# A change to a kernel

A Trainium2 kernel in raw Bass. Each change is traced through the code before it is run; then its result is given, and at the end why.

## The inputs

The reference program's inputs, by name, type and shape:

~~~text
x: float32 [4, 256, 128]
ctx_1024: float32 [4, 512, 128]
L0_attn_W_dq: float32 [64, 128]
L0_attn_W_uq: float32 [128, 64]
L0_attn_W_dkv: float32 [64, 128]
L0_attn_W_uk: float32 [128, 64]
L0_attn_W_uv: float32 [128, 64]
L0_attn_W_o: float32 [128, 128]
L0_xattn_Wq: float32 [128, 128]
L0_xattn_Wkv: float32 [128, 256]
L0_xattn_Wout: float32 [128, 128]
L0_xattn_bout: float32 [128]
L0_ffn_Win: float32 [128, 64]
L0_ffn_bin_: float32 [64]
L0_ffn_W1: float32 [64, 16]
L0_ffn_b1: float32 [64, 16]
L0_ffn_W2: float32 [64, 16]
L0_ffn_b2: float32 [64]
L0_ffn_Wout: float32 [64, 128]
L0_ffn_bout: float32 [128]
~~~

## The kernel

This version passes the check below. Parts that the changes do not touch are left out, as marked.

~~~python
import concourse.bass as bass
from concourse import mybir
from contextlib import ExitStack
F32 = mybir.dt.float32
F32R = mybir.dt.float32r
BF16 = mybir.dt.bfloat16
ALU = mybir.AluOpType
ACT = mybir.ActivationFunctionType
AX = mybir.AxisListType
B, T, C = 4, 256, 128
MEM = 512
NH, HS = 16, 8
KVL = QL = 64
NG, HG = 4, 4
P = 128
QT = T // P
# ... lines 17 to 22 stand in the diff
NEG = -3.0e38
BANK = 512
FM, FH = 64, 16
FG = FM * FH // P
# ... lines 27 to 42 stand in the diff
    own = [("own", 0, 4, 0), ("own", 0, 2, 1), ("own", 2, 2, 1)]
    if kind(t) == 1:
        return own
    return [("mem", j, 1, qt) for j in range(HG) for qt in range(QT)] + own
def exp_banks(t):
    nk = (2 if kind(t) == 1 else KEYS2 // P)
    return [(kt, h, 2, 0) for kt in range(nk - 1) for h in (0, 2)] + [(nk - 1, 0, 4, P)]
def key_tiles(t):
    return 2 if kind(t) == 1 else KEYS2 // P
# ... lines 52 to 54 left out
def schedule():
    todo, out, done = [], [], set()
    slot, count = [0], [0]
    def later(delay, *stage):
        count[0] += 1
        todo.append((slot[0] + delay, count[0], stage))
    def emit(*stage):
        out.append(stage)
        done.add(stage)
        what, n = stage[0], stage[1]
# ... lines 65 to 92 left out
        elif what == "mlp_in":
            for i in range(FG // 2):
                later(3 + i, "hidden", n, i)
        elif what == "hidden" and stage[2] == FG // 2 - 1:
            later(2, "mlp_mid", n)
        elif what == "mlp_mid":
            later(2, "mlp_out", n)
# ... lines 100 to 102 left out
            if not ready:
                return
            todo.remove(ready[0])
            emit(*ready[0][2])
# ... lines 107 to 112 stand in the diff
    while maxima or exps:
        slot[0] += 1
        if exps:
            t, j = exps[0]
            if j or (t in shifted and slot[0] >= shifted[t] + LAG):
                exps.pop(0)
                banks = exp_banks(t)
                emit("exp", t, j)
                kt = banks[j][0]
                if j == len(banks) - 1 or banks[j + 1][0] != kt:
                    later(PV_DELAY, "pv", t, kt)
                    if kt == key_tiles(t) - 1:
                        later(PV_DELAY, "drain", t)
# ... lines 126 to 135 left out
def decoder_layer(nc, x_rows, xT, ctxT, w64, wa, wb, sel, biases, out):
    ctx = ExitStack()
    with ctx:
        def sb(name, shape, dt=F32):
            return ctx.enter_context(nc.sbuf_tensor(name, shape, dt))
        def sem(name):
            return ctx.enter_context(nc.semaphore(name))
        plan = schedule()
# ... lines 144 to 149 left out
        sel_r = sb("sel_r", [P, FG * P], F32R)
# ... lines 151 to 156 left out
        minus_half = sb("minus_half", [P, QT])
        fold = sb("fold", [P, 4, P])
        w1 = sb("w1", [P, 3, P])
        x_sb = sb("x_sb", [P, B * QT, C])
        xT_sb = sb("xT_sb", [P, B * T])
        ctxT_sb = sb("ctxT_sb", [P, B * MEM])
        ks1 = sb("ks1", [P, NG, B * T], F32R)
        ks2 = sb("ks2", [P, 2, NG, KEYS2], F32R)
        qm = sb("qm", [P, QBUFS, NH, T], F32R)
        sel_f = sb("sel_f", [P, FG * P])
        split_q = sb("split_q", [P, 2, T], F32R)
        split_k = sb("split_k", [P, 2, T], F32R)
        v1 = sb("v1", [P, B * QT, NH, HS + 1])
        v2 = sb("v2", [P, B, KEYS2 // P, NH, HS + 1])
# ... lines 171 to 178 stand in the diff
        res = sb("res", [P, QT, C])
        stats = sb("stats", [P, QT, 6])
        moments = sb("moments", [P, QT, 2])
        vpe = sb("vpe", [P, QT])
        rstd = sb("rstd", [P, QT])
        x1 = sb("x1", [P, B, QT, C])
        x1b = sb("x1b", [P, B, QT, C])
# ... lines 186 to 204 stand in the diff
        sbank = [bank(i) for i in range(SBANKS)]
        tbank = [bank(SBANKS + i) for i in range(TBANKS)]
        obank = [bank(SBANKS + TBANKS + i) for i in range(OBANKS)]
# ... lines 208 to 216 stand in the diff
        pro_ready = sem("pro_ready")
# ... lines 218 to 232 stand in the diff
        var_ready, rstd_ready, x1_ready, x1b_ready, x2_ready, x2b_ready, x3_ready = (
            sem(n) for n in ("var_ready", "rstd_ready", "x1_ready", "x1b_ready", "x2_ready", "x2b_ready", "x3_ready"))
        split_hi = sem("split_hi")
# ... lines 236 to 242 stand in the diff
        pv_no = {s: n for n, s in enumerate(s for s in plan if s[0] == "pv")}
        ln_no = {s: n for n, s in enumerate(s for s in plan if s[0] in ("ln1", "wo", "mlp_out"))}
        causal_no = {s: n for n, s in enumerate(s for s in plan if s[0] == "pv" and kind(s[1]) == 2 and diagonal(s[1], s[2]) is not None)}
        hi_no = {s: n for n, s in enumerate(s for s in plan if s[0] == "proj" and s[2] in "qk")}
        def last_exp(t, kt):
            return 1 + max(exp_no[("exp", t, j)] for j, bk in enumerate(exp_banks(t)) if bk[0] == kt)
        def unit_pvs(u):
            return 1 + max(n for p, n in pv_no.items() if p[1] // NG == u)
# ... lines 251 to 310 stand in the diff
                    sp.wait_ge(freed, use + 1)
                    if what == "q":
                        put(scr_q2[b], split_q[:, :, :].bitcast(F32), Q_SLOTS, spread_q[b])
                    else:
                        put(scr_k2[b], split_k[:, :, :].bitcast(F32), K_SLOTS, spread_k[b])
                elif s[0] == "load_q":
# ... lines 317 to 325 stand in the diff
                    sp.wait_ge(pv_done, unit_pvs(B + b - 2))
# ... lines 327 to 333 stand in the diff
                    sp.wait_ge(x3_ready, b + 1)
                    sp.dma_start(out[b].rearrange("(n p) c -> p n c", p=P), x3[:, b % 2, :, :]).then_inc(stored[b], 16)
            for b in range(B):
# ... lines 337 to 359 stand in the diff
                if s[0] == "pv" and s in causal_no:
                    t, kt = s[1], s[2]
                    d = diagonal(t, kt)
                    pool.wait_ge(exp_done, last_exp(t, kt))
                    tile = probs[:, pv_no[s] % PRING, :, d * P:(d + 1) * P]
                    nc.gpsimd.affine_select(out=tile, in_=tile, compare_op=ALU.is_ge, fill=0.0, base=0,
                                            pattern=[[0, HG], [1, P]], channel_multiplier=-1).then_inc(causal_done, 1)
                elif s in ln_no:
# ... lines 368 to 374 left out
                    if s[0] == "ln1":
                        pool.wait_ge(x1_ready, b + 1)
                        for i in range(QT):
                            last = nc.gpsimd.tensor_add(x1b[:, b, i, :], x1[:, b, i, :], bias_sb[:, 0:C])
                        last.then_inc(x1b_ready, 1)
                    elif s[0] == "wo":
                        pool.wait_ge(x2_ready, b + 1)
                        if b:
                            pool.wait_ge(x3_ready, b)
                        for i in range(QT):
                            last = nc.gpsimd.tensor_add(x2b[:, i, :], x2[:, i, :], bias_sb[:, C:2 * C])
# ... lines 386 to 412 stand in the diff
                    ring = pv_no[("pv", t, kt)]
                    act.wait_ge(scoresT_ready, n + 1)
# ... lines 415 to 422 stand in the diff
                elif what == "shift":
                    t = s[1]
                    g, u = t % NG, t // NG
                    m, freed, use = misc(s)
# ... lines 427 to 433 stand in the diff
                    if t >= 2:
                        act.wait_ge(misc_ready, misc_no[("norm", t - 2)] + 1)
                    nc.scalar.activation(headsT[:, t % 2, :], obank[t % OBANKS][:, 0:T], ACT.Copy).then_inc(heads_drained, 1)
                elif what in ("x1T", "yT", "x2T"):
                    b = s[1]
                    m, freed, use = misc(s)
                    act.wait_ge(misc_ready, misc_no[s] + 1)
                    dst = {"x1T": x1T[:, b % 2, :], "yT": yT, "x2T": x2T[:, :]}[what]
                    nc.scalar.activation(dst, m[:, 0:T], ACT.Copy).then_inc(freed, 1)
                elif what == "proj":
                    b, w = s[1], s[2]
                    m, freed, use = misc(s)
                    act.wait_ge(misc_ready, misc_no[s] + 1)
                    if w == "v":
                        for k in range(QT):
                            last = nc.scalar.activation(v2[:, b, MEM // P + k, :, 0:HS],
                                                        m[:, k * P:(k + 1) * P].rearrange("p (h d) -> p h d", h=NH), ACT.Copy)
# ... lines 451 to 457 stand in the diff
                    b, i = s[1], s[2]
                    m, freed, use = misc(s)
                    act.wait_ge(misc_ready, misc_no[s] + 1)
                    if b and i == 0:
                        act.wait_ge(misc_ready, misc_no[("mlp_mid", b - 1)] + 1)
                    for k in range(2):
                        f = 2 * i + k
                        last = nc.scalar.activation(hid[:, f, :], m[:, k * T:(k + 1) * T], ACT.Relu,
                                                    scale=wb_sb[:, WB["w1"] + f:WB["w1"] + f + 1],
# ... lines 467 to 469 left out
        def _(dve):
            steps = [0]
            def link(ins):
# ... lines 473 to 491 stand in the diff
                    for f in range(FG):
                        last = nc.vector.tensor_scalar(w2x[:, f, :], wb_sb[:, WB["place"] + 32 * f:WB["place"] + 32 * f + 32],
                                                       wb_sb[:, WB["w2"] + f:WB["w2"] + f + 1], None, ALU.mult)
# ... lines 495 to 503 stand in the diff
                for i in range(QT):
                    last = nc.vector.bn_stats(stats[:, i, :], res[:, i, :])
                link(last)
                for i in range(QT):
# ... lines 508 to 510 left out
                for i in range(QT):
                    last = nc.vector.tensor_scalar(dst[:, i, :], res[:, i, :], moments[:, i, 0:1], rstd[:, i:i + 1],
                                                   ALU.subtract, ALU.mult)
# ... lines 514 to 520 stand in the diff
                    dve.wait_ge(scores_ready, n + 1)
                    part = {"mem": 0, "own": 1}[src]
                    width = BANK // nh
                    tile = sbank[n % SBANKS].rearrange("p (h k) -> p h k", h=nh)
                    col = qt * HG + j
                    if kind(t) == 1:
                        nc.vector.tensor_reduce(nmax[:, t % 2, col:col + nh], tile, axis=AX.X, op=ALU.max,
                                                negate=True).then_inc(max_done, 1)
# ... lines 529 to 544 stand in the diff
                    m, freed, use = misc(s)
                    dve.wait_ge(misc_ready, misc_no[s] + 1)
                    o = m[:, 0:QT * P].rearrange("p (n r) -> p n r", r=32)
                    link(nc.vector.reciprocal(rsum[:, t % 2, :], o[:, :, HS]))
                    for i in range(QT):
                        dst = y[:, u % 2, i, g * HG * HS:(g + 1) * HG * HS].rearrange("p (j d) -> p j d", j=HG)
                        last = nc.vector.tensor_tensor(dst, o[:, i * HG:(i + 1) * HG, 0:HS],
                                                       rsum[:, t % 2, i * HG:(i + 1) * HG].unsqueeze(2).to_broadcast([P, HG, HS]), ALU.mult)
                    last.then_inc(freed, 1)
                elif what == "ln1":
# ... lines 555 to 560 stand in the diff
                    b, w = s[1], s[2]
                    m, freed, use = misc(s)
                    dve.wait_ge(split_hi, hi_no[s] + 1)
                    sp_ = split_q if w == "q" else split_k
                    nc.vector.tensor_sub(sp_[:, 1, :], m[:, 0:T], sp_[:, 0, :].bitcast(F32)).then_inc(freed, 1)
                elif what == "wo":
                    b = s[1]
                    m, freed, use = misc(s)
                    dve.wait_ge(misc_ready, misc_no[s] + 1)
                    dve.wait_ge(x1b_ready, b + 1)
                    nc.vector.tensor_add(res[:, :, :].rearrange("p n c -> p (n c)"), m[:, 0:QT * C],
                                         x1b[:, b, :, :].rearrange("p n c -> p (n c)")).then_inc(freed, 1)
                    dve.wait_ge(freed, use + 1)
# ... lines 574 to 576 left out
                elif what == "mlp_in":
                    b = s[1]
                    m, freed, use = misc(s)
                    dve.wait_ge(misc_ready, misc_no[s] + 1)
                    nc.vector.tensor_scalar(feat, m[:, 0:T], wb_sb[:, WB["bin"]:WB["bin"] + 1], None,
                                            ALU.add).then_inc(freed, 1)
                    dve.wait_ge(freed, use + 1)
# ... lines 584 to 586 left out
                elif what == "mlp_mid":
                    m, freed, use = misc(s)
                    dve.wait_ge(misc_ready, misc_no[s] + 1)
                    nc.vector.tensor_scalar(midT, m[:, 0:T], wb_sb[:, WB["b2"]:WB["b2"] + 1], None,
                                            ALU.add).then_inc(freed, 1)
                elif what == "mlp_out":
                    b = s[1]
                    m, freed, use = misc(s)
                    dve.wait_ge(misc_ready, misc_no[s] + 1)
# ... lines 596 to 598 left out
                    dve.wait_ge(freed, use + 1)
# ... lines 600 to 603 left out
        def _(pe):
            ident = wa_sb[:, WA["ident"]:WA["ident"] + P]
            def w64c(name):
                return w64_sb[:, W64[name]:W64[name] + P]
            def wbc(name):
                return wb_sb[:, WB[name]:WB[name] + P]
            pe.wait_ge(w64_in, 16)
            pe.wait_ge(wa_in, 16)
            operands = {"Wq": (w64c("dq"), w64c("uqT")), "WqT": (w64c("uqT"), w64c("dq")),
                        "VE": (wa_sb[:, WA["uv"]:WA["uv"] + KVL], wa_sb[:, WA["oT"]:WA["oT"] + P]),
                        "KET": (wa_sb[:, WA["uk"]:WA["uk"] + KVL], fold[:, 0, :]),
                        "Wv": (w64c("dkv"), fold[0:KVL, 2, :]), "Wk": (w64c("dkv"), fold[0:KVL, 1, :])}
            for n, name in enumerate(fold_chain):
# ... lines 617 to 654 stand in the diff
                    pe.wait_ge(freed, use)
# ... lines 656 to 671 stand in the diff
                    if n >= SBANKS:
                        pe.wait_ge(max_done, n - SBANKS + 1)
                    sk = sbank[n % SBANKS]
                    width = BANK // nh
                    def lhs(jj):
                        return qm[0:STACK, u % QBUFS, g * HG + jj, qt * P:(qt + 1) * P]
                    if src == "mem":
                        last = nc.tensor.matmul(sk, lhs(j), ks2[0:STACK, b % 2, g, 0:MEM], start=True, stop=True)
                    else:
                        for k in range(nh):
                            o = sk[:, k * width:(k + 1) * width]
                            if u < B:
                                keys = ks1[0:STACK, g, b * T:b * T + width]
                            else:
                                keys = ks2[0:STACK, b % 2, g, MEM:MEM + width]
                            nc.tensor.matmul(o, lhs(j + k), keys, start=True, stop=False)
                            last = nc.tensor.matmul(o[:, width - P:width], ident_b[:, :], neg[:, :], start=False, stop=True)
                    last.then_inc(scores_ready, 1)
# ... lines 690 to 701 stand in the diff
                    n = exp_no[s]
# ... lines 703 to 711 stand in the diff
                    queries = qm[0:ROWS, u % QBUFS, g * HG + h:g * HG + h + nh, q0:T]
                    if kind(t) == 2 or diagonal(t, kt) is None:
                        nc.tensor.matmul(tbank[n % TBANKS], keys, queries, start=True, stop=True).then_inc(scoresT_ready, 1)
                    else:
                        nc.tensor.matmul(tbank[n % TBANKS], keys, queries, start=True, stop=False)
                        tile = tbank[n % TBANKS].rearrange("p (h q) -> p h q", h=nh)[:, :, 0:P]
                        nc.tensor.matmul(tile, ident_b[:, :], negT[:, 0:nh, :], start=False, stop=True).then_inc(scoresT_ready, 1)
                elif what == "pv":
                    t, kt = s[1], s[2]
                    g, u = t % NG, t // NG
# ... lines 722 to 726 left out
                    if kt == 0 and t >= OBANKS:
                        pe.wait_ge(heads_drained, t - OBANKS + 1)
# ... lines 729 to 734 left out
                elif what == "norm":
# ... lines 736 to 740 left out
                    last.then_inc(misc_ready, 1)
                elif what in ("x1T", "yT", "x2T"):
                    b = s[1]
                    m = open_misc(s)
                    if what == "x1T":
                        pe.wait_ge(x1_ready, b + 1)
                        src = x1[:, b]
                    elif what == "yT":
                        _, freed, use = misc(("norm", NG * (B + b) + NG - 1))
                        pe.wait_ge(freed, use + 1)
                        src = y[:, (B + b) % 2]
                    else:
                        pe.wait_ge(x2_ready, b + 1)
                        src = x2
                    for i in range(QT):
                        last = nc.tensor.transpose(m[:, i * P:(i + 1) * P], src[:, i, :], ident)
                    last.then_inc(misc_ready, 1)
                elif what == "proj":
                    b, w = s[1], s[2]
                    m = open_misc(s)
                    _, freed, use = misc(("x1T", b))
                    pe.wait_ge(freed, use + 1)
# ... lines 763 to 766 left out
                    else:
                        last = nc.tensor.matmul(m[:, 0:T], wbc(w), x1T[:, b % 2, :], start=True, stop=True)
                    last.then_inc(misc_ready, 1)
                elif what == "wo":
                    m = open_misc(s)
                    _, freed, use = misc(("yT", s[1]))
                    pe.wait_ge(freed, use + 1)
                    for i in range(QT):
                        last = nc.tensor.matmul(m[:, i * P:(i + 1) * P], yT[:, i * P:(i + 1) * P], wbc("out"), start=True, stop=True)
                    last.then_inc(misc_ready, 1)
                elif what == "mlp_in":
                    m = open_misc(s)
                    _, freed, use = misc(("x2T", s[1]))
                    pe.wait_ge(freed, use + 1)
                    nc.tensor.matmul(m[:, 0:T], wbc("in2"), x2T[:, :], start=True, stop=True).then_inc(misc_ready, 1)
# ... lines 782 to 787 stand in the diff
                        last = nc.tensor.matmul(m[:, k * T:(k + 1) * T], sel_r[:, f * P:(f + 1) * P], feat_s[:, :], start=True, stop=True)
                    last.then_inc(misc_ready, 1)
                elif what == "mlp_mid":
                    m = open_misc(s)
                    for i in range(FG // 2):
                        _, freed, use = misc(("hidden", s[1], i))
                        pe.wait_ge(freed, use + 1)
# ... lines 795 to 798 left out
                    last.then_inc(misc_ready, 1)
                elif what == "mlp_out":
                    m = open_misc(s)
                    _, freed, use = misc(("mlp_mid", s[1]))
                    pe.wait_ge(freed, use + 1)
                    for i in range(QT):
                        last = nc.tensor.matmul(m[:, i * P:(i + 1) * P], midT[:, i * P:(i + 1) * P], wbc("fout"), start=True, stop=True)
                    last.then_inc(misc_ready, 1)
# ... lines 807 to 813 left out
def kernel(**inputs):
# ... lines 815 to 819 left out
    hidden = np.arange(FM * FH).reshape(FG, P)
    feature = hidden // FH
    sel = (np.arange(P)[:, None, None] % FM == feature[None]).reshape(P, FG * P).astype(f32)
    col = (np.arange(FG)[:, None] // 4) * 8 + (np.arange(P)[None, :] // FH)
    place = (np.arange(32)[None, None, :] == col.T[:, :, None]).reshape(P, FG * 32).astype(f32)
    x, c = a["x"], a["ctx_1024"]
    cols = lambda w: w.reshape(FG, P).T
# ... lines 827 to 846 left out
~~~

## The check

Each version is built for the chip and then run in the instruction-level simulator with its race detector on. The run must end, and the outputs must be finite and agree with the reference within bounds. A version can fail by a data race, a semaphore race, a deadlock, NaN or inf, wrong values, a read of memory that it has not written, or a refusal by the build. The simulator fills memory that was never written with NaN and refuses most reads of bytes that still belong to an earlier tile.

## Change 1, to the kernel above

~~~diff
--- before.py
+++ after.py
@@ -17,6 +17,7 @@
 KEYS2 = MEM + T
 SLOTS = 3
 STACK = HG * SLOTS * HS
+PUTS = 2
 ROWS = STACK + 2
 SCALE = float(HS) ** -0.5
 EPS = 1e-5
@@ -27,16 +28,22 @@
 UNITS = 2 * B
 STEPS = UNITS * NG
 LAG = 9
-PV_DELAY = 3
+LATE_FROM, LATE_EVERY = 2, 3
+SPLIT_JOBS = 10
+PUT_AT = (1, 2, 6, 8, 10, 12, 18, 24)
+PV_DELAY = 4
 AHEAD = 6
 QBUFS = 3
 SBANKS, TBANKS, OBANKS, MBANKS = 3, 2, 1, 2
-PRING = 6
+PRING = 7
 W64 = {"dq": 0, "uqT": 128, "dkv": 256}
 WA = {"uk": 0, "uv": 64, "oT": 128, "ident": 256}
 WB = {"q": 0, "k": 128, "v": 256, "out": 384, "in2": 512, "fout": 640, "bin": 768, "w1": 769, "b1": 777,
       "w2": 785, "b2": 793, "place": 794}
+CHUNKS = [(0, T), (T, T), (2 * T, 2 * T)]
 WB_COLS = 794 + FG * 32
+PROLOGUE = [("q1", 0), ("k1", 0), ("q1", 1), ("k1", 1), ("v1", 0), ("q1", 2), ("k1", 2), ("m", 0), ("v1", 1), ("vm", 0)]
+LATE = [("m", 1), ("vm", 1), ("m", 2), ("vm", 2), ("m", 3), ("vm", 3)]
 def kind(t):
     return 1 if t < B * NG else 2
 def max_banks(t):
@@ -107,6 +114,11 @@
     def loaded(t):
         u = t // NG
         return (u < QBUFS or ("load_q", u) in done) and (u < B or ("load_own", u - B) in done)
+    for i, job in enumerate(LATE):
+        later(LATE_FROM + LATE_EVERY * i, "late", *job)
+    for n in range(2, SPLIT_JOBS):
+        later(PUT_AT[n - 2], "put0", n)
+        later(PUT_AT[n - 2] + 2, "load0", n)
     shifted = {}
     maxima = [(t, i) for t in range(STEPS) for i in range(len(max_banks(t)))]
     exps = [(t, j) for t in range(STEPS) for j in range(len(exp_banks(t)))]
@@ -171,8 +183,8 @@
         probs = sb("probs", [P, PRING, HG, T])
         pmax = sb("pmax", [P, 2, QT * HG, 2])
         nmax = sb("nmax", [P, 2, QT * HG])
-        shift_h = sb("shift_h", [HG, NG, T], F32R)
-        shift_l = sb("shift_l", [HG, NG, T], F32R)
+        nmax_s = sb("nmax_s", [P, 2, QT, 2 * HG])
+        shift_rows = sb("shift_rows", [2 * HG, NG, T], F32R)
         headsT = sb("headsT", [P, 2, T])
         rsum = sb("rsum", [P, 2, QT * HG])
         y = sb("y", [P, 2, QT, C])
@@ -186,19 +198,21 @@
         x1T = sb("x1T", [P, 2, T])
         yT, feat, feat_h, midT = (xT_sb[:, i * T:(i + 1) * T] for i in range(4))
         hid = ctxT_sb[:, :].rearrange("p (f t) -> p f t", f=FG)
-        split0 = [probs[:, n % PRING, :, :].rearrange("p (a h) t -> p a (h t)", a=2) for n in range(8)]
+        split0 = [probs[:, n, :, :].rearrange("p (a h) t -> p a (h t)", a=2) for n in range(PRING)]
+        split0 += [x.rearrange("p b q c -> p (b q c)").rearrange("p (a t) -> p a t", a=2) for x in (x1, x1b)] + split0[:1]
+        SPLITS = PRING + 2
         x2 = sb("x2", [P, QT, C])
         x2b = sb("x2b", [P, QT, C])
         x2T = sb("x2T", [P, T])
         feat_s = sb("feat_s", [P, T], F32R)
         x3 = sb("x3", [P, 2, QT, C])
-        scr_q1 = nc.dram_tensor("scr_q1", [2, NG * HG, SLOTS, HS, 512], F32, kind="Internal").ap()
-        scr_k1 = nc.dram_tensor("scr_k1", [2, NG * HG, SLOTS, HS, 512], F32, kind="Internal").ap()
-        scr_m = nc.dram_tensor("scr_m", [B, NG * HG, SLOTS, HS, MEM], F32, kind="Internal").ap()
-        scr_q2 = nc.dram_tensor("scr_q2", [B, NG * HG, SLOTS, HS, T], F32, kind="Internal").ap()
-        scr_k2 = nc.dram_tensor("scr_k2", [B, NG * HG, SLOTS, HS, T], F32, kind="Internal").ap()
-        K_SLOTS = (0, 0, 1)
-        Q_SLOTS = (0, 1, 0)
+        scr_q1 = nc.dram_tensor("scr_q1", [P, SLOTS, B * T], F32, kind="Internal").ap()
+        scr_k1 = nc.dram_tensor("scr_k1", [P, SLOTS, B * T], F32, kind="Internal").ap()
+        scr_m = nc.dram_tensor("scr_m", [B, P, SLOTS, MEM], F32, kind="Internal").ap()
+        scr_q2 = nc.dram_tensor("scr_q2", [B, P, SLOTS, T], F32, kind="Internal").ap()
+        scr_k2 = nc.dram_tensor("scr_k2", [B, P, SLOTS, T], F32, kind="Internal").ap()
+        Q_SLOTS = (0, 2)
+        K_SLOTS = (1, 0)
         psum = ctx.enter_context(nc.psum_tensor("psum", [P, 8 * BANK], F32))
         def bank(n):
             return psum[:, n * BANK:(n + 1) * BANK]
@@ -208,9 +222,11 @@
         mbank = [bank(SBANKS + TBANKS + OBANKS + i) for i in range(MBANKS)]
         fold_bank = [bank(6), bank(7)]
         w64_in, wa_in, wb_in, sel_in, bias_in = (sem(n) for n in ("w64_in", "wa_in", "wb_in", "sel_in", "bias_in"))
-        x_in, xT_in, ctxT_in = sem("x_in"), sem("xT_in"), sem("ctxT_in")
+        x_in, xT_in, xT_rest_in, ctxT_in = sem("x_in"), sem("xT_in"), sem("xT_rest_in"), sem("ctxT_in")
+        sel_ready = sem("sel_ready")
         consts_ready = sem("consts_ready")
         neg_step = sem("neg_step")
+        ones_ready = sem("ones_ready")
         pool_step, vec_step = sem("pool_step"), sem("vec_step")
         vec_consts = sem("vec_consts")
         q_zeroed = [sem(f"q_zeroed{i}") for i in range(QBUFS)]
@@ -218,15 +234,14 @@
         pro_hi = sem("pro_hi")
         pro_done = [sem(f"pro_done{i}") for i in range(8)]
         folded = sem("folded")
-        spread0 = [sem(f"spread0_{n}") for n in range(8)]
+        spread0 = [sem(f"spread0_{n}") for n in range(10)]
         q_stacked = [sem(f"q_stacked{i}") for i in range(UNITS)]
-        k1_stacked = [sem("k1_stacked0"), sem("k1_stacked1")]
+        k1_stacked = [sem(f"k1_stacked{c}") for c in range(len(CHUNKS))]
         mem_stacked = [sem(f"mem_stacked{b}") for b in range(B)]
         self_stacked = [sem(f"self_stacked{b}") for b in range(B)]
         scores_ready, max_done, nmax_ready = sem("scores_ready"), sem("max_done"), sem("nmax_ready")
         misc_ready = sem("misc_ready")
         misc_freed = [sem("misc_freed0"), sem("misc_freed1")]
-        shift_hi = sem("shift_hi")
         shift_loaded = [sem(f"shift_loaded{g}") for g in range(NG)]
         scoresT_ready, exp_done, causal_done, pv_done = (sem(n) for n in ("scoresT_ready", "exp_done", "causal_done", "pv_done"))
         heads_drained, normed = sem("heads_drained"), sem("normed")
@@ -236,7 +251,7 @@
         hidden_done = sem("hidden_done")
         spread_q, spread_k = [sem(f"spread_q{b}") for b in range(B)], [sem(f"spread_k{b}") for b in range(B)]
         stored = [sem(f"stored{b}") for b in range(B)]
-        misc_users = ("shift", "norm", "x1T", "proj", "yT", "wo", "x2T", "mlp_in", "hidden", "mlp_mid", "mlp_out")
+        misc_users = ("late", "shift", "norm", "x1T", "proj", "yT", "wo", "x2T", "mlp_in", "hidden", "mlp_mid", "mlp_out")
         misc_no = {s: n for n, s in enumerate(s for s in plan if s[0] in misc_users)}
         max_no = {s: n for n, s in enumerate(s for s in plan if s[0] == "max")}
         exp_no = {s: n for n, s in enumerate(s for s in plan if s[0] == "exp")}
@@ -251,60 +266,79 @@
         def misc(s):
             n = misc_no[s]
             return mbank[n % MBANKS], misc_freed[n % MBANKS], n // MBANKS
-        fold_chain = ["Wq", "WqT", "VE", "KET", "Wv", "Wk"]
-        pro = [("q1", 0), ("k1", 0), ("v1", 0), ("m", 0), ("q1", 1), ("k1", 1), ("m", 1), ("v1", 1), ("vm", 0),
-               ("m", 2), ("vm", 1), ("m", 3), ("vm", 2), ("vm", 3)]
-        split_jobs = [s for s in pro if s[0] in ("q1", "k1", "m")]
+        fold_chain = ["WqT", "Wq", "KET", "VE", "Wk", "Wv"]
+        pro = PROLOGUE
+        late = [s[1:] for s in plan if s[0] == "late"]
+        split_jobs = [s for s in pro + late if s[0] in ("q1", "k1", "m")]
+        pro_cols = {s: CHUNKS[s[1]][1] if s[0] in ("q1", "k1") else 512 for s in split_jobs}
         pro_bank = {s: i % (SBANKS + TBANKS) for i, s in enumerate(pro)}
         pro_use = {s: i // (SBANKS + TBANKS) for i, s in enumerate(pro)}
         PRO_LAST = [sum(1 for s in pro if pro_bank[s] == i) for i in range(SBANKS + TBANKS)]
+        def drained(s):
+            if s in pro:
+                return pro_done[pro_bank[s]], pro_use[s] + 1
+            _, freed, use = misc(("late",) + s)
+            return freed, use + 1
         block = ctx.enter_context(nc.Block())
         @block.sync
         def _(sp):
             sp.dma_start(w64_sb[:, :], w64).then_inc(w64_in, 16)
             sp.dma_start(wa_sb[:, :], wa).then_inc(wa_in, 16)
-            sp.dma_start(xT_sb[:, :], xT).then_inc(xT_in, 16)
+            sp.dma_start(xT_sb[:, 0:512], xT[:, 0:512]).then_inc(xT_in, 16)
+            sp.dma_start(xT_sb[:, 512:], xT[:, 512:]).then_inc(xT_rest_in, 16)
             def put(scratch, halves, slots, signal):
-                for s, part in enumerate(slots):
-                    sp.dma_start(scratch[:, s, :, :], halves[:, part, :]).then_inc(signal, 16)
+                both, again = slots
+                sp.dma_start(scratch[:, both:both + 2, :], halves).then_inc(signal, 16)
+                sp.dma_start(scratch[:, again, :], halves[:, 0, :]).then_inc(signal, 16)
             def take_keys(dst, scratch, signal):
-                sp.dma_start(dst.bitcast(F32), scratch.rearrange("(g j) s d t -> (j s d) g t", g=NG)).then_inc(signal, 16)
+                sp.dma_start(dst.bitcast(F32), scratch.rearrange("(g r) s t -> (r s) g t", g=NG)).then_inc(signal, 16)
             def take_queries(u, scratch, t0, signal):
                 dst = qm[:, u % QBUFS, :, :].rearrange("p (g j) t -> p g j t", g=NG)
-                src = scratch.rearrange("(g j) s d t -> j (s d) g t", g=NG)
+                src = scratch.rearrange("(g j d) s t -> j (d s) g t", g=NG, j=HG)
                 rows = SLOTS * HS
                 for j in range(HG):
                     sp.dma_start(dst[j * rows:(j + 1) * rows, :, j, :].bitcast(F32),
                                  src[j, :, :, t0:t0 + T]).then_inc(signal, 16)
+            def put_prologue(n):
+                name, c = s = split_jobs[n]
+                done, value = drained(s)
+                sp.wait_ge(done, value)
+                cols = pro_cols[s]
+                if name == "m":
+                    put(scr_m[c], split0[n], K_SLOTS, spread0[n])
+                else:
+                    t0 = CHUNKS[c][0]
+                    scratch, slots = (scr_q1, Q_SLOTS) if name == "q1" else (scr_k1, K_SLOTS)
+                    put(scratch[:, :, t0:t0 + cols], split0[n][:, :, 0:cols], slots, spread0[n])
             def load_prologue(n):
                 name, c = split_jobs[n]
-                sp.wait_ge(spread0[n], 16 * SLOTS)
+                sp.wait_ge(spread0[n], 16 * PUTS)
                 if name == "k1":
-                    take_keys(ks1[0:STACK, :, 512 * c:512 * (c + 1)], scr_k1[c], k1_stacked[c])
+                    t0, cols = CHUNKS[c]
+                    take_keys(ks1[0:STACK, :, t0:t0 + cols], scr_k1[:, :, t0:t0 + cols], k1_stacked[c])
                 elif name == "m":
                     if c < 2:
                         take_keys(ks2[0:STACK, c, :, 0:MEM], scr_m[c], mem_stacked[c])
                 else:
-                    for u in range(2 * c, min(2 * c + 2, QBUFS)):
-                        sp.wait_ge(q_zeroed[u], 1)
-                        take_queries(u, scr_q1[c], (u % 2) * T, q_stacked[u])
-            for n, s in enumerate(split_jobs):
-                sp.wait_ge(pro_done[pro_bank[s]], pro_use[s] + 1)
-                scratch, slots = {"q1": (scr_q1, Q_SLOTS), "k1": (scr_k1, K_SLOTS), "m": (scr_m, K_SLOTS)}[s[0]]
-                put(scratch[s[1]], split0[n], slots, spread0[n])
-                if n >= 1:
-                    load_prologue(n - 1)
-            load_prologue(len(split_jobs) - 1)
+                    sp.wait_ge(q_zeroed[c], 1)
+                    take_queries(c, scr_q1, c * T, q_stacked[c])
+            put_prologue(0)
+            put_prologue(1)
+            load_prologue(1)
+            load_prologue(0)
             for s in plan:
+                if s[0] == "put0":
+                    put_prologue(s[1])
+                elif s[0] == "load0":
+                    load_prologue(s[1])
                 if s[0] == "shift":
                     t = s[1]
                     g = t % NG
                     _, freed, use = misc(s)
-                    sp.wait_ge(shift_hi, t + 1)
                     sp.wait_ge(freed, use + 1)
-                    for r, part in enumerate((shift_h, shift_l)):
+                    for r in range(2):
                         row = qm[STACK + r:STACK + r + 1, (t // NG) % QBUFS, g * HG:(g + 1) * HG, :]
-                        sp.dma_start(row.bitcast(F32), part[:, g, :].bitcast(F32)).then_inc(shift_loaded[g], 16)
+                        sp.dma_start(row.bitcast(F32), shift_rows[r * HG:(r + 1) * HG, g, :].bitcast(F32)).then_inc(shift_loaded[g], 16)
                 elif s[0] == "spread":
                     b, what = s[1], s[2]
                     _, freed, use = misc(("proj", b, what))
@@ -317,9 +351,9 @@
                     u = s[1]
                     sp.wait_ge(pv_done, unit_pvs(u - QBUFS))
                     if u < B:
-                        take_queries(u, scr_q1[u // 2], (u % 2) * T, q_stacked[u])
+                        take_queries(u, scr_q1, u * T, q_stacked[u])
                     else:
-                        sp.wait_ge(spread_q[u - B], 16 * SLOTS)
+                        sp.wait_ge(spread_q[u - B], 16 * PUTS)
                         take_queries(u, scr_q2[u - B], 0, q_stacked[u])
                 elif s[0] == "load_mem":
                     b = s[1]
@@ -327,7 +361,7 @@
                     take_keys(ks2[0:STACK, b % 2, :, 0:MEM], scr_m[b], mem_stacked[b])
                 elif s[0] == "load_own":
                     b = s[1]
-                    sp.wait_ge(spread_k[b], 16 * SLOTS)
+                    sp.wait_ge(spread_k[b], 16 * PUTS)
                     take_keys(ks2[0:STACK, b % 2, :, MEM:], scr_k2[b], self_stacked[b])
                 elif s[0] == "mlp_out":
                     b = s[1]
@@ -337,23 +371,27 @@
                 sp.wait_ge(stored[b], 16)
         @block.gpsimd
         def _(pool):
-            nc.gpsimd.memset(ks1[STACK:ROWS, :, :].bitcast(F32), 1.0).then_inc(neg_step, 1)
-            nc.gpsimd.memset(ks2[STACK:ROWS, :, :, :].bitcast(F32), 1.0).then_inc(consts_ready, 1)
-            pool.wait_ge(neg_step, 1)
-            pool.wait_ge(consts_ready, 1)
+            nc.gpsimd.memset(qm[:, 0, :, :].bitcast(F32), 0.0).then_inc(q_zeroed[0], 1)
             nc.gpsimd.memset(neg[:, :], 0.0).then_inc(neg_step, 1)
             nc.gpsimd.memset(negT[:, :, :], 0.0).then_inc(neg_step, 1)
-            pool.wait_ge(neg_step, 3)
+            pool.wait_ge(neg_step, 2)
             nc.gpsimd.affine_select(out=negT[:, :, :], in_=negT[:, :, :], compare_op=ALU.is_ge, fill=NEG, base=0,
                                     pattern=[[0, HG], [1, P]], channel_multiplier=-1).then_inc(consts_ready, 1)
             nc.gpsimd.affine_select(out=neg[:, :], in_=neg[:, :], compare_op=ALU.is_ge, fill=NEG, base=0,
                                     pattern=[[-1, P]], channel_multiplier=1).then_inc(consts_ready, 1)
+            nc.gpsimd.memset(v1[:, :, :, HS], 1.0).then_inc(consts_ready, 1)
+            nc.gpsimd.memset(v2[:, :, :, :, HS], 1.0).then_inc(consts_ready, 1)
             nc.gpsimd.memset(minus_half[:, :], -0.5).then_inc(consts_ready, 1)
-            nc.gpsimd.memset(v1[:, :, :, HS], 1.0).then_inc(consts_ready, 1)
+            nc.gpsimd.memset(qm[:, 1, :, :].bitcast(F32), 0.0).then_inc(q_zeroed[1], 1)
             nc.gpsimd.memset(qm[:, 2, :, :].bitcast(F32), 0.0).then_inc(q_zeroed[2], 1)
-            nc.gpsimd.memset(v2[:, :, :, :, HS], 1.0).then_inc(consts_ready, 1)
+            pool.wait_ge(q_zeroed[1], 1)
+            pool.wait_ge(consts_ready, 5)
+            pool.wait_ge(q_zeroed[2], 1)
+            nc.gpsimd.memset(ks1[STACK:ROWS, :, :].bitcast(F32), 1.0).then_inc(ones_ready, 1)
+            nc.gpsimd.memset(ks2[STACK:ROWS, :, :, :].bitcast(F32), 1.0).then_inc(ones_ready, 1)
+            pool.wait_ge(ones_ready, 2)
             pool.wait_ge(sel_in, 16)
-            nc.gpsimd.tensor_copy(sel_r[:, :], sel_f[:, :]).then_inc(consts_ready, 1)
+            nc.gpsimd.tensor_copy(sel_r[:, :], sel_f[:, :]).then_inc(sel_ready, 1)
             steps = 0
             pool.wait_ge(bias_in, 16)
             for s in plan:
@@ -386,27 +424,34 @@
                         last.then_inc(x2b_ready, 1)
         @block.scalar
         def _(act):
+            act.wait_ge(wa_in, 16)
             act.dma_start(wb_sb[:, :], wb).then_inc(wb_in, 16)
             act.dma_start(ctxT_sb[:, :], ctxT).then_inc(ctxT_in, 16)
             act.dma_start(x_sb[:, :, :], x_rows.rearrange("(n p) c -> p n c", p=P)).then_inc(x_in, 16)
             act.dma_start(bias_sb[:, :], biases.to_broadcast([P, 2 * C])).then_inc(bias_in, 16)
             act.dma_start(sel_f[:, :], sel).then_inc(sel_in, 16)
-            for i, s in enumerate(pro):
-                act.wait_ge(pro_ready, i + 1)
+            def drain_product(s, bk):
                 if s[0] in ("v1", "vm"):
-                    src = bank(pro_bank[s]).rearrange("p (n h d) -> p n h d", n=4, h=NH)
+                    src = bk.rearrange("p (n h d) -> p n h d", n=4, h=NH)
                     dst = (v1[:, 4 * s[1]:4 * s[1] + 4] if s[0] == "v1" else v2[:, s[1], 0:4])[:, :, :, 0:HS]
                     for k in range(4):
                         last = nc.scalar.activation(dst[:, k], src[:, k], ACT.Copy)
-                    last.then_inc(pro_done[pro_bank[s]], 1)
+                    last.then_inc(drained(s)[0], 1)
                 else:
                     n = split_jobs.index(s)
-                    if n >= PRING:
-                        act.wait_ge(spread0[n - PRING], 16 * SLOTS)
-                    nc.scalar.activation(split0[n][:, 0, :].bitcast(F32R), bank(pro_bank[s]), ACT.Copy).then_inc(pro_hi, 1)
+                    if n >= SPLITS:
+                        act.wait_ge(spread0[n - SPLITS], 16 * PUTS)
+                    cols = pro_cols[s]
+                    nc.scalar.activation(split0[n][:, 0, 0:cols].bitcast(F32R), bk[:, 0:cols], ACT.Copy).then_inc(pro_hi, 1)
+            for i, s in enumerate(pro):
+                act.wait_ge(pro_ready, i + 1)
+                drain_product(s, bank(pro_bank[s]))
             for s in plan:
                 what = s[0]
-                if what == "exp":
+                if what == "late":
+                    act.wait_ge(misc_ready, misc_no[s] + 1)
+                    drain_product(s[1:], misc(s)[0])
+                elif what == "exp":
                     t, j = s[1], s[2]
                     n = exp_no[s]
                     kt, h, nh, q0 = exp_banks(t)[j]
@@ -415,8 +460,8 @@
                     if h == 0 and ring >= PRING:
                         act.wait_ge(pv_done, ring - PRING + 1)
                     if h == 0 and ring < PRING:
-                        for m in range(ring, len(split_jobs), PRING):
-                            act.wait_ge(spread0[m], 16 * SLOTS)
+                        for m in range(ring, len(split_jobs), SPLITS):
+                            act.wait_ge(spread0[m], 16 * PUTS)
                     src = tbank[n % TBANKS].rearrange("p (h q) -> p h q", h=nh)
                     nc.scalar.activation(probs[:, ring % PRING, h:h + nh, q0:T], src, ACT.Exp,
                                          scale=SCALE).then_inc(exp_done, 1)
@@ -427,7 +472,7 @@
                     act.wait_ge(misc_ready, misc_no[s] + 1)
                     if u:
                         act.wait_ge(shift_loaded[g], 32 * u)
-                    nc.scalar.activation(shift_h[:, g, :], m[0:HG, 0:T], ACT.Copy).then_inc(shift_hi, 1)
+                    nc.scalar.activation(shift_rows[:, g, :], m[0:2 * HG, 0:T], ACT.Copy).then_inc(freed, 1)
                 elif what == "drain":
                     t = s[1]
                     act.wait_ge(pv_done, before(s, "pv"))
@@ -451,7 +496,7 @@
                         last.then_inc(freed, 1)
                     else:
                         if b:
-                            act.wait_ge((spread_q if w == "q" else spread_k)[b - 1], 16 * SLOTS)
+                            act.wait_ge((spread_q if w == "q" else spread_k)[b - 1], 16 * PUTS)
                         dst = (split_q if w == "q" else split_k)[:, 0, :]
                         nc.scalar.activation(dst, m[:, 0:T], ACT.Copy).then_inc(split_hi, 1)
                 elif what == "hidden":
@@ -473,19 +518,24 @@
                 steps[0] += 1
                 ins.then_inc(vec_step, 1)
                 dve.wait_ge(vec_step, steps[0])
-            nc.vector.memset(qm[:, 0, :, :].bitcast(F32), 0.0).then_inc(q_zeroed[0], 1)
+            for i in range(OBANKS):
+                last = nc.vector.memset(obank[i][:, 0:T], 0.0)
+            last.then_inc(vec_consts, 1)
             fold_dst = {"Wq": w1[:, 0, :], "WqT": fold[:, 0, :], "KET": fold[0:KVL, 1, :], "VE": fold[0:KVL, 2, :],
                         "Wv": w1[:, 2, :], "Wk": w1[:, 1, :]}
             for n, name in enumerate(fold_chain):
                 dve.wait_ge(folded, n + 1)
                 rows = KVL if name in ("KET", "VE") else P
                 nc.vector.tensor_copy(fold_dst[name], fold_bank[n % 2][0:rows, 0:P]).then_inc(pro_done[6 + n % 2], 1)
-            nc.vector.memset(qm[:, 1, :, :].bitcast(F32), 0.0).then_inc(q_zeroed[1], 1)
-            for n, s in enumerate(split_jobs):
+            def low_half(s, bk):
+                n, cols = split_jobs.index(s), pro_cols[s]
                 dve.wait_ge(pro_hi, n + 1)
-                nc.vector.tensor_sub(split0[n][:, 1, :].bitcast(F32R), bank(pro_bank[s]),
-                                     split0[n][:, 0, :]).then_inc(pro_done[pro_bank[s]], 1)
-                if n == 1:
+                nc.vector.tensor_sub(split0[n][:, 1, 0:cols].bitcast(F32R), bk[:, 0:cols],
+                                     split0[n][:, 0, 0:cols]).then_inc(drained(s)[0], 1)
+            for s in pro:
+                if s in split_jobs:
+                    low_half(s, bank(pro_bank[s]))
+                elif s == ("v1", 0):
                     dve.wait_ge(wa_in, 16)
                     nc.vector.tensor_copy(ident_b[:, :], wa_sb[:, WA["ident"]:WA["ident"] + P]).then_inc(vec_consts, 1)
                     dve.wait_ge(wb_in, 16)
@@ -495,9 +545,6 @@
                     last.then_inc(vec_consts, 1)
                     nc.vector.memset(low_rows[0:FM, :], 0.0)
                     nc.vector.memset(low_rows[FM:P, :], -1.0).then_inc(vec_consts, 1)
-                    for i in range(OBANKS):
-                        last = nc.vector.memset(obank[i][:, 0:T], 0.0)
-                    last.then_inc(vec_consts, 1)
             dve.wait_ge(x_in, 16)
             def layer_norm(s, dst):
                 n = ln_no[s]
@@ -514,7 +561,10 @@
                 return last
             for s in plan:
                 what = s[0]
-                if what == "max":
+                if what == "late":
+                    if s[1:] in split_jobs:
+                        low_half(s[1:], misc(s)[0])
+                elif what == "max":
                     t, i = s[1], s[2]
                     n = max_no[s]
                     src, j, nh, qt = max_banks(t)[i]
@@ -529,16 +579,17 @@
                     else:
                         nc.vector.tensor_reduce(pmax[:, t % 2, col:col + nh, part], tile, axis=AX.X,
                                                 op=ALU.max).then_inc(max_done, 1)
-                        if i == len(max_banks(t)) - 1:
-                            dve.wait_ge(max_done, n + 1)
-                            nc.vector.tensor_reduce(nmax[:, t % 2, :], pmax[:, t % 2, :, :], axis=AX.X, op=ALU.max,
-                                                    negate=True).then_inc(nmax_ready, 1)
-                elif what == "shift":
-                    t = s[1]
-                    g = t % NG
-                    m, freed, use = misc(s)
-                    dve.wait_ge(shift_hi, t + 1)
-                    nc.vector.tensor_sub(shift_l[:, g, :], m[0:HG, 0:T], shift_h[:, g, :].bitcast(F32)).then_inc(freed, 1)
+                    if i == len(max_banks(t)) - 1:
+                        dve.wait_ge(max_done, n + 1)
+                        if kind(t) == 2:
+                            link(nc.vector.tensor_reduce(nmax[:, t % 2, :], pmax[:, t % 2, :, :], axis=AX.X, op=ALU.max,
+                                                         negate=True))
+                        whole = nmax[:, t % 2, :].rearrange("p (q j) -> p q j", q=QT)
+                        if t >= 2:
+                            dve.wait_ge(misc_ready, misc_no[("shift", t - 2)] + 1)
+                        high, low = nmax_s[:, t % 2, :, 0:HG], nmax_s[:, t % 2, :, HG:]
+                        link(nc.vector.tensor_copy(high.bitcast(F32R), whole))
+                        nc.vector.tensor_sub(low, whole, high).then_inc(nmax_ready, 1)
                 elif what == "norm":
                     t = s[1]
                     g, u = t % NG, t // NG
@@ -555,6 +606,9 @@
                     b = s[1]
                     _, freed, use = misc(("norm", 4 * b + 3))
                     dve.wait_ge(freed, use + 1)
+                    if b == 0:
+                        for n in range(PRING, SPLITS):
+                            dve.wait_ge(spread0[n], 16 * PUTS)
                     link(nc.vector.tensor_add(res[:, :, :], y[:, b % 2, :, :], x_sb[:, QT * b:QT * (b + 1), :]))
                     layer_norm(s, x1[:, b]).then_inc(x1_ready, 1)
                 elif what == "proj" and s[2] in "qk":
@@ -617,38 +671,39 @@
                 lhs, rhs = operands[name]
                 if n >= 2:
                     pe.wait_ge(pro_done[6 + n % 2], n // 2)
-                if name == "Wk":
-                    pe.wait_ge(pro_done[6 + fold_chain.index("KET") % 2], fold_chain.index("KET") // 2 + 1)
                 rows = KVL if name in ("KET", "VE") else P
                 nc.tensor.matmul(fold_bank[n % 2][0:rows, 0:P], lhs, rhs, start=True, stop=True).then_inc(folded, 1)
+            def product(s, bk):
+                name, c = s
+                if name in ("q1", "k1"):
+                    t0, cols = CHUNKS[c]
+                    return nc.tensor.matmul(bk[:, 0:cols], w1[:, 0 if name == "q1" else 1, :], xT_sb[:, t0:t0 + cols],
+                                            start=True, stop=True)
+                if name == "m":
+                    return nc.tensor.matmul(bk, wbc("k"), ctxT_sb[:, MEM * c:MEM * (c + 1)], start=True, stop=True)
+                for k in range(4):
+                    col = 512 * c + k * P
+                    lhs = xT_sb[:, col:col + P] if name == "v1" else ctxT_sb[:, col:col + P]
+                    last = nc.tensor.matmul(bk[:, k * P:(k + 1) * P], lhs, w1[:, 2, :] if name == "v1" else wbc("v"),
+                                            start=True, stop=True)
+                return last
             for i, s in enumerate(pro):
-                name, c = s
-                bk = bank(pro_bank[s])
                 if pro_use[s]:
                     pe.wait_ge(pro_done[pro_bank[s]], pro_use[s])
                 if i == 0:
                     pe.wait_ge(xT_in, 16)
+                    pe.wait_ge(pro_done[6 + fold_chain.index("Wq") % 2], fold_chain.index("Wq") // 2 + 1)
+                if i == 1:
                     for k in range(2):
                         pe.wait_ge(pro_done[6 + k], 3)
+                if s == ("q1", 2):
+                    pe.wait_ge(xT_rest_in, 16)
                 if s == ("m", 0):
                     pe.wait_ge(wb_in, 16)
                     pe.wait_ge(ctxT_in, 16)
-                if name in ("q1", "k1"):
-                    last = nc.tensor.matmul(bk, w1[:, 0 if name == "q1" else 1, :], xT_sb[:, 512 * c:512 * (c + 1)],
-                                            start=True, stop=True)
-                elif name == "m":
-                    last = nc.tensor.matmul(bk, wbc("k"), ctxT_sb[:, MEM * c:MEM * (c + 1)], start=True, stop=True)
-                else:
-                    for k in range(4):
-                        col = 512 * c + k * P
-                        lhs = xT_sb[:, col:col + P] if name == "v1" else ctxT_sb[:, col:col + P]
-                        last = nc.tensor.matmul(bk[:, k * P:(k + 1) * P], lhs, w1[:, 2, :] if name == "v1" else wbc("v"),
-                                                start=True, stop=True)
-                last.then_inc(pro_ready, 1)
-            pe.wait_ge(consts_ready, 7)
+                product(s, bank(pro_bank[s])).then_inc(pro_ready, 1)
+            pe.wait_ge(consts_ready, 5)
             pe.wait_ge(vec_consts, 4)
-            for i in range(SBANKS + TBANKS):
-                pe.wait_ge(pro_done[i], PRO_LAST[i])
             def open_misc(s):
                 m, freed, use = misc(s)
                 if use:
@@ -656,16 +711,20 @@
                 return m
             for s in plan:
                 what = s[0]
-                if what == "max":
+                if what == "late":
+                    product(s[1:], open_misc(s)).then_inc(misc_ready, 1)
+                elif what == "max":
                     t, i = s[1], s[2]
                     n = max_no[s]
                     g, u = t % NG, t // NG
                     b = u % B
+                    if n < SBANKS:
+                        pe.wait_ge(pro_done[n], PRO_LAST[n])
                     src, j, nh, qt = max_banks(t)[i]
                     if i == 0 and g == 0:
                         pe.wait_ge(q_stacked[u], 16 * HG)
                         if u < B:
-                            pe.wait_ge(k1_stacked[b // 2], 16)
+                            pe.wait_ge(k1_stacked[min(b, 2)], 16)
                         else:
                             pe.wait_ge(mem_stacked[b], 16)
                             pe.wait_ge(self_stacked[b], 16)
@@ -690,12 +749,9 @@
                 elif what == "shift":
                     t = s[1]
                     m = open_misc(s)
-                    if kind(t) == 1:
-                        pe.wait_ge(max_done, 1 + max_no[("max", t, len(max_banks(t)) - 1)])
-                    else:
-                        pe.wait_ge(nmax_ready, t - B * NG + 1)
+                    pe.wait_ge(nmax_ready, t + 1)
                     for qt in range(QT):
-                        last = nc.tensor.transpose(m[0:HG, qt * P:(qt + 1) * P], nmax[:, t % 2, qt * HG:(qt + 1) * HG], ident)
+                        last = nc.tensor.transpose(m[0:2 * HG, qt * P:(qt + 1) * P], nmax_s[:, t % 2, qt, :], ident)
                     last.then_inc(misc_ready, 1)
                 elif what == "exp":
                     t, j = s[1], s[2]
@@ -703,9 +759,13 @@
                     g, u = t % NG, t // NG
                     b = u % B
                     kt, h, nh, q0 = exp_banks(t)[j]
+                    if j == 0 and g == 0:
+                        pe.wait_ge(ones_ready, 1 if u < B else 2)
                     if j == 0:
                         pe.wait_ge(shift_loaded[g], 32 * (u + 1))
-                    if n >= TBANKS:
+                    if n < TBANKS:
+                        pe.wait_ge(pro_done[SBANKS + n], PRO_LAST[SBANKS + n])
+                    else:
                         pe.wait_ge(exp_done, n - TBANKS + 1)
                     keys = (ks1[0:ROWS, g, b * T + kt * P:b * T + (kt + 1) * P] if u < B
                             else ks2[0:ROWS, b % 2, g, kt * P:(kt + 1) * P])
@@ -782,6 +842,7 @@
                 elif what == "hidden":
                     b, i = s[1], s[2]
                     m = open_misc(s)
+                    pe.wait_ge(sel_ready, 1)
                     pe.wait_ge(hidden_done, b + 1)
                     for k in range(2):
                         f = 2 * i + k
~~~

### Trace

1. Hunks in order.
 - Constants: PUTS 2, LATE_FROM/LATE_EVERY 2/3, SPLIT_JOBS 10, PUT_AT, PV_DELAY 4, PRING 7, CHUNKS, PROLOGUE, LATE.
 - schedule(): adds "late", "put0", "load0" stages.
 - SBUF: shift_h/shift_l become nmax_s and shift_rows.
 - split0 now covers seven probs slots, x1, x1b, and slot 0 again; SPLITS = 9.
 - DRAM scratch becomes [P, SLOTS, cols].
 - Semaphores: xT_rest_in, sel_ready, ones_ready, ten spread0, three k1_stacked; shift_hi goes.
 - Folds are reordered; `drained` picks pro_done or misc_freed.
 - sync: put/take layouts, put_prologue, puts moved into the plan.
 - gpsimd: memsets reordered.
 - scalar: drain_product, late stage, exp's spread0 wait, shift copy.
 - vector: obank memset first, low_half, nmax split, ln1 wait.
 - tensor: product, late stage, per-bank waits, shift transposes of 8 rows, sel_ready.

2. Scratch layout. 128 rows = g(4) x j(4) x d(8). `put` with Q_SLOTS (0, 2) writes slots 0,1 = high,low and slot 2 = high. K_SLOTS (1, 0) writes slots 1,2 = high,low and slot 0 = high. The old tuples gave Q (high, low, high) and K (high, high, low), so they agree. Keys place row r*3+s with r = j*8+d, i.e. j*24+d*3+s. Queries place j*24 + (d*3+s). The rows match, and (r s) merges because the r stride is three s strides. Two DMAs at 16 each give 32 = 16*PUTS.

3. Folds. WqT(0), Wq(1), KET(2), VE(3), Wk(4), Wv(5). KET reads fold 0: n=2 waits pro_done[6] >= 1, which is WqT. Wk reads fold 1: n=4 waits pro_done[6] >= 2, which is KET. Wv reads fold 2: n=5 waits pro_done[7] >= 2, which is VE. The first product needs Wq: pro_done[7] >= 1. The second product waits for 3 on both. Is every fold copied out before the late products reuse banks 6 and 7? Yes: that same wait for 3 stands on the tensor queue before the plan.

4. Chunks. q1 has units 0, 1 and a 512-column chunk for units 2 and 3. `k1_stacked[min(b, 2)]` maps units 0,1,2,3 to 0,1,2,2. Product ("q1", 2) reads columns 512 on, after xT_rest_in; the ("v1", 0) product reads columns 0..511 only, loaded under xT_in. ("v1", 1) comes after ("q1", 2). These close.

5. gpsimd. Plain consts_ready increments are two selects, v1, v2, minus_half: 5, and tensor waits for 5. ones_ready reaches 2 after both memsets; exp waits 1 for u < B. Could 1 be met by the second memset rather than the first? The Trainium skill says the Q7 cores are not joined between Pool instructions, but completion of an instruction needs all eight cores. Both memsets touch partitions 96 and 97, which belong to core 6. Core 6 takes instructions in order, so the case is at most doubtful; idle cores still send a dummy request. No failure is shown. SBUF growth: probs +4096 B, shift rows -4096 B, nmax_s +128 B per partition; small.

6. Shift path. nmax_s holds high and low in 8 columns per qt; the transpose gives rows 0..3 high, 4..7 low. scalar copies 8 rows and increments freed once. sync loads two rows, 32 per tile, matching `32 * (u + 1)`. The t-2 reuse waits on the misc_ready of shift t-2. Closed.

7. Split buffers. split_jobs = q1 0, k1 0, q1 1, k1 1, q1 2, k1 2, m 0 (seven), then m 1, m 2, m 3: indices 7, 8, 9. The list `split0` has 7 + 2 + 1 = 10 entries; index 7 is x1, 8 is x1b, and 9 is `split0[:1]`, which is probs slot 0. Vector's ln1 waits spread0[7] and [8] before writing x1. That closes 7 and 8.

8. Job 9 against the exp ring. scalar, at the first exp of a ring slot below PRING:
 `for m in range(ring, len(split_jobs), SPLITS): act.wait_ge(spread0[m], 16 * PUTS)`.
 For exp (0, 0), pv (0, 0) is the first pv, ring 0: range(0, 10, 9) = 0, 9. So scalar waits for spread0[9] >= 32. Who raises it? Only put_prologue(9), reached on sync at stage put0 9, due at `PUT_AT[7]` = 24. Does that stage precede everything that depends on scalar passing exp (0, 0)?

9. Slots by hand. Unit 0 tiles have three max banks and three exp banks; kind 2 tiles have 8+3 = 11 max and 5*2+1 = 11 exp banks. The equal counts suit one of each per slot; the lines that pop maxima (126 to 135) are left out. On that pace maxima of t=0 end at slot 3, t=1 at 6, t=2 at 9. Vector's last max of t=2 waits for the transposes of shift 0, and tensor can run only SBANKS = 3 maxima ahead. So a working plan has shift 0 by about slot 12. exp (0, 0) is then due at shift + LAG 9, at latest about 21; with a shift delay of a few slots it is nearer 14 to 16. Both are before 24.

10. Job 9's own supply. put_prologue(9) on sync first waits `drained(("m", 3))`, raised by vector's low_half after scalar's high copy in stage late m 3, due at slot 2 + 3*4 = 14. If exp (0, 0) comes ahead of it on scalar, the cycle is direct: scalar exp waits for spread0[9], that needs sync's put, that needs scalar's late copy behind the exp.

11. If late m 3 comes ahead of exp instead, does it close? On sync, all stages before put0 9 must finish. Among them are the shifts of t=3, 4, 5 (maxima ending near slots 12, 15, 18), each with `sp.wait_ge(freed, use + 1)`, raised by scalar's shift copy. The copies placed after exp (0, 0) on scalar cannot run while scalar stands in its wait. Sync therefore never reaches slot 24. ScalarE's queue is FIFO by the Trainium skill's PSUM page, so nothing passes the blocked exp. The cycle stands in this case too.

12. Could a put be emitted early? `later(PUT_AT[n - 2], "put0", n)` files it with slot[0] + delay = 24, and jobs are taken from `ready`, whose definition is left out. The name and the delays point to due stages only. For ring 0 only m = 9 is late; rings 1 to 6 wait for m = 1..6. Job 6 (m 0) is put at slot 10 and its drain is in the prologue, so it closes.

13. Rank. The layout, folds, chunks and shift path hold. The wait by exp (0, 0) on spread0[9] needs a put that the plan places after it, with no timing dependence, and it comes before any output exists. The left-out pacing lines are the only doubt. The forecast is a deadlock among scalar, sync and then the rest.

Verdict before the run: it deadlocks (chance of passing: 12 in 100).

### Result

The version deadlocked.

~~~text
DeadlockException: Deadlock detected!
simulate(): machine quiescent with 40 timeline(s) still parked — deadlock:
  core 0 I-118: parked on SemWait { wait: SyncWait { sync_type: semaphore, id: 163, ant_name: Some("misc_freed0"), wait_mode: sem_ge_imm, wait_value: Some(5), wait_reg: None }, receive_overhead_ns: 0 }
  core 0 I-1479: parked on SemWait { wait: SyncWait { sync_type: semaphore, id: 120, ant_name: Some("pro_hi"), wait_mode: sem_ge_imm, wait_value: Some(10), wait_reg: None }, receive_overhead_ns: 7 }
  core 0 I-2612: parked on SemWait { wait: SyncWait { sync_type: semaphore, id: 170, ant_name: Some("exp_done"), wait_mode: sem_ge_imm, wait_value: Some(1), wait_reg: None }, receive_overhead_ns: 29 }
[cut]
~~~

## Trying a fix

Steps 8 and 10 found it. `pro_hi` 10 is vector's `low_half` of job 9, so scalar's high copy never ran; `exp_done` 1 is tensor's third exp bank behind exp (0, 0). `misc_freed0` 5 belongs to the ninth misc stage, likely on sync. The message is cut.

~~~diff
--- before.py
+++ after.py
@@ -200,5 +200,6 @@
         hid = ctxT_sb[:, :].rearrange("p (f t) -> p f t", f=FG)
         split0 = [probs[:, n, :, :].rearrange("p (a h) t -> p a (h t)", a=2) for n in range(PRING)]
-        split0 += [x.rearrange("p b q c -> p (b q c)").rearrange("p (a t) -> p a t", a=2) for x in (x1, x1b)] + split0[:1]
+        split0 += [x.rearrange("p b q c -> p (b q c)").rearrange("p (a t) -> p a t", a=2) for x in (x1, x1b)]
+        split0 += [sel_f[:, :].rearrange("p (a t) -> p a t", a=2)]
         SPLITS = PRING + 2
         x2 = sb("x2", [P, QT, C])
@@ -441,5 +442,5 @@
                     n = split_jobs.index(s)
                     if n >= SPLITS:
-                        act.wait_ge(spread0[n - SPLITS], 16 * PUTS)
+                        act.wait_ge(sel_ready, 1)
                     cols = pro_cols[s]
                     nc.scalar.activation(split0[n][:, 0, 0:cols].bitcast(F32R), bk[:, 0:cols], ACT.Copy).then_inc(pro_hi, 1)
@@ -461,6 +462,5 @@
                         act.wait_ge(pv_done, ring - PRING + 1)
                     if h == 0 and ring < PRING:
-                        for m in range(ring, len(split_jobs), SPLITS):
-                            act.wait_ge(spread0[m], 16 * PUTS)
+                        act.wait_ge(spread0[ring], 16 * PUTS)
                     src = tbank[n % TBANKS].rearrange("p (h q) -> p h q", h=nh)
                     nc.scalar.activation(probs[:, ring % PRING, h:h + nh, q0:T], src, ACT.Exp,
~~~

Job 9 moves to `sel_f`, whose 1024 columns fit two halves of 512 and which is dead once Pool's copy raises `sel_ready`. Among the puts, exp (0, 0) then waits only for `spread0[0]`, put before the plan, whatever the stage order. No SBUF is added. The risks are a left-out use of `sel_f` and a second fault that the early deadlock hid; a pass is still likelier. Chance of passing: 77 in 100.

The patched version passed the check.

The run confirms the cure: with job 9 in `sel_f`, exp (0, 0) no longer waits for a put behind itself, and neither a second fault nor a left-out use of `sel_f` showed; the patched version was not run on a chip. The `sel_ready` wait is needed order. Late staging stays, but late m 3's high copy now depends on Pool's copy. The guard `n >= SPLITS` fits job 9 only.

## Why change 1 failed

The deciding rule is that an engine must not wait for a signal whose supply needs a later instruction of that same engine. It comes from the code's waits plus the Trainium skill's PSUM page: ScalarE's queue is strict FIFO. A chip would hang too.

Before the change, scalar made the high copies of all eight split jobs and sync issued all their puts ahead of the plan. An exp's wait for a job that shared its probs slot could therefore never stand ahead of that job's copy.

The trace in hindsight. Steps 8 and 10 decided it. The run settles step 10's open condition in favour of exp coming ahead of late m 3, so step 11's alternative did not arise.

Step 5 is false in "which belong to core 6": both memsets start at partition 96, and cores are counted from the operand's start, so core 0 serves the two rows. Its closure on one core taking them in order is unaffected.

Steps 9, 11 and 12 rested on left-out pacing lines. The patched version does not need them for exp (0, 0), which waits for job 0 alone among the puts, besides `scoresT_ready`.

To carry over. When a staging buffer shares memory with a ring that a later stage writes, and its producer is moved into the plan, check that the ring writer's wait for the buffer is not ahead, on the same engine, of any instruction that the buffer's release needs, directly or through other engines; the copy that fills it is one.
